# A change to a kernel

A Trainium2 kernel in raw Bass for eight cores. Each change is traced through the code before it is run; then its result is given, and at the end why.

## The inputs

From the reference program:

~~~python
kernel_name = 'mk_adaln_d1_jaxref_2048_7e5292'
~~~

The reference program's inputs, by name, type and shape, before any split over the cores:

~~~text
L0_attn_x: float32 [8, 2048, 2048]
L0_attn_Wq: float32 [2048, 2048]
L0_attn_Wk: float32 [2048, 512]
L0_attn_Wv: float32 [2048, 512]
L0_attn_Wo: float32 [2048, 2048]
L0_ffn_gate_w: float32 [2048, 6144]
L0_ffn_up_w: float32 [2048, 6144]
L0_ffn_down_w: float32 [6144, 2048]
L0_ffn_gate_scale: float32 [6144]
L0_ffn_up_scale: float32 [6144]
L0_ffn_down_scale: float32 [2048]
L0_c: float32 [8, 2048]
L0_wmod: float32 [2048, 12288]
~~~

## The kernel

This version passes the check below. Parts that the changes do not touch are left out, as marked.

~~~python
import math
from contextlib import ExitStack
import numpy as np
import concourse.bass as bass
import concourse.mybir as mybir
from concourse.bass_utils import run_bass_kernel_spmd
F32 = mybir.dt.float32
BF16 = mybir.dt.bfloat16
F8 = mybir.dt.float8e4
AF = mybir.ActivationFunctionType
ALU = mybir.AluOpType
AX = mybir.AxisListType
D = 2048
T = 2048
NK = 16
H, HK, HD = 16, 4, 128
I = 6144
NM = 48
EPS = 1e-5
QSCALE = 1.0 / math.sqrt(HD)
BIG = 1e30
SA, CA, GA_, SB, CB, GB_ = range(6)
_CACHE = {}
MODS = [(v, s) for s in range(4) for v in (SB, CB)]
MOD_STEP = [0, 1, 2, 3, 4, 5, 7, 8]
WB_SEQ = [["wv"] + [("m",) + MODS[i] for i in range(6)] + ["wq2"]
          + [("m", GA_, s) for s in range(4)],
          ["wk", "wq1"] + [("m",) + MODS[i] for i in (6, 7)] + ["wq3"]]
def attention_plan():
    plan = [[] for _ in range(262)]
    def put(tiles, first, slots):
        n = 16 * len(tiles)
        for i in range(n):
            sl = plan[first + i * slots // n]
            tile, kc = tiles[i // 16], i % 16
            if sl and sl[-1][0] == tile:
                sl[-1][2] = kc + 1
            else:
                sl.append([tile, kc, kc + 1])
    for j in range(15):
        tiles = [("q", j + 1, r) for r in range(4)]
        if j in MOD_STEP:
            tiles.append(("m",) + MODS[MOD_STEP.index(j)])
        if j == 12:
            tiles.insert(2, ("m", GA_, 0))
        if j == 13:
            tiles.insert(1, ("m", GA_, 1))
        if j == 14:
            tiles.insert(0, ("m", GA_, 2))
        put(tiles, 16 * j, 16)
    put([("m", GA_, 3)] + [("wo", t) for t in range(4)], 240, 20)
    return plan
PLAN = attention_plan()
def dense_order():
    order = [("m", CA, s) for s in range(4)]
    order += [("v", tc) for tc in range(8)]
    order += [("k", tt, kh) for tt in range(2) for kh in range(4)]
    order += [("v", tc) for tc in range(8, 16)]
    for i in range(8):
        order += [("k", 2 + i // 4, i % 4), ("sa", i)]
    order += [("b", 0), ("b", 1)]
    order += [("q", 0, r) for r in range(4)]
    for sl in PLAN:
        order += [tile for tile, lo, hi in sl if hi == 16]
    order += [("wo", t) for t in range(4, 64)]
    return order
ORDER = dense_order()
IDX = {key: i for i, key in enumerate(ORDER)}
LN1 = ([(b, dc) for s in range(4) for b in range(2) for dc in range(4 * s, 4 * s + 4)]
       + [(b, dc) for b in (2, 3) for dc in range(16)])
LN2_WO = {w0 + i: (16 * b + 2 * i, 16 * b + 2 * i + 2)
          for b, w0 in enumerate((19, 35, 51)) for i in range(8)}
LN2_FF = {2 + i: (48 + 2 * i, 50 + 2 * i) for i in range(8)}
FF_MOD = {52: 0, 62: 1, 72: 2, 82: 3}
DN_LAG = [6 * tc // 8 for tc in range(8)]
NSL = 262
def pos(b):
    return (b + 2) % 4
def key_blocks(qc):
    return min(qc + 1, 5)
def build():
    nc = bass.Bass("TRN2", target_bir_lowering=False)
    stack = ExitStack()
    def dram(name, shape, dtype, kind):
        return nc.dram_tensor(name, shape, dtype, kind=kind).ap()
# ... lines 86 to 90 left out
    wmod = dram("wmod", [D, 6 * D], F32, "ExternalInput")
# ... lines 92 to 98 left out
    mask = dram("mask", [128, 2, 128], F32, "ExternalInput")
# ... lines 100 to 102 left out
    BASE, LIMIT = 16640, 229344
    def sb(name, shape, dtype, off):
        size = int(np.prod(shape[1:])) * mybir.dt.size(dtype)
        assert off % 32 == 0 and off + size <= LIMIT, (name, off, size)
        return nc.alloc_sbuf_tensor_at(name, shape, dtype, offset=off)
    O_S = BASE
    id_bf = sb("id_bf", [128, 128], BF16, O_S)
    s_mask = sb("s_mask", [128, 2, 128], BF16, O_S + 256)
# ... lines 111 to 114 left out
    modc = sb("modc", [128, 4, 16], F32, O_S + 2048)
# ... lines 116 to 124 left out
    bias = sb("bias", [128, 2, 4], F32, O_S + 4256)
    O_C = O_S + 4608
    csib = sb("csib", [128, 16, 128], BF16, O_C)
    wot = sb("wot", [128, 2, 512], F32, O_C)
    O_H = O_C + 4096
    h = sb("h", [128, 4, 16, 512], BF16, O_H)
    wos = sb("wos", [128, 4, 16, 512], BF16, O_H)
    fuse = sb("fuse", [128, NM, 1024], BF16, O_H)
    O_A = O_H + 65536
    at = sb("at", [128, 4, 16, 512], BF16, O_A)
    O_K = O_A + 65536
    kv_at = [(O_A + 16384 * pos(0) + 12288, O_A + 16384 * pos(1) + 12288),
             (O_A + 16384 * pos(2) + 12288, O_A + 16384 * pos(3) + 12288),
             (O_K, O_K + 4096), (O_K + 8192, O_K + 12288)]
    k_fm = [sb("k_fm%d" % g, [128, T], BF16, kv_at[g][0]) for g in range(4)]
    v_tm = [sb("v_tm%d" % g, [128, 16, 128], BF16, kv_at[g][1]) for g in range(4)]
    gu8 = sb("gu8", [128, 2, 2, 16, 512], F8, O_A + 32768)
    ga_b = sb("ga_b", [128, D], F32, O_K)
    gb_b = sb("gb_b", [128, D], F32, O_K)
    ds_b = sb("ds_b", [128, 4, 512], F32, O_K + 8192)
    yx = sb("yx", [128, 2, 512], F32, O_K + 8192)
    yt = sb("yt", [128, 2, 512], F32, O_K + 12288)
    O_B = O_K + 16384
    wb = sb("wb", [128, 2, 16, 512], BF16, O_B)
    x1c = [sb("x1c%d" % i, [128, D], F32, off) for i, off in
           enumerate((O_B + 16384, O_B + 24576, O_K + 8192))]
    ws = sb("ws", [128, 16, 512], BF16, O_B + 16384)
    O_Q = O_B + 32768
    q_fm = sb("q_fm", [128, 2, 4, 512], BF16, O_Q)
    s_p = sb("s_p", [128, 3, 640], BF16, O_Q + 8192)
    s_pt = sb("s_pt", [128, 2, 5, 4, 128], BF16, O_Q + 12032)
    h2st = sb("h2st", [128, 3, 512], BF16, O_Q + 16384)
    sy = sb("sy", [128, 2, 512], BF16, O_Q + 19456)
    h2b = [sb("h2b0", [128, 16, 512], BF16, O_B),
           sb("h2b1", [128, 16, 512], BF16, O_Q)]
    wa = [sb("wa0", [128, 16, 512], BF16, O_Q),
          sb("wa1", [128, 16, 512], BF16, O_H + 49152)]
    sah = sb("sah", [128, 2, 16, 256], BF16, O_Q)
    xs = [sb("xs%d" % i, [128, D], F32, O_A + 16384 * i + 4096) for i in range(2)]
    wq0 = [sb("wq0%d" % i, [128, 8, 512], BF16, O_A + 16384 * i + 4096)
           for i in range(2)]
    xh_at = [O_A + 16384 * (2 + i // 3) + 4096 * (i % 3) for i in range(6)]
    xh_at += [O_A, O_A + 16384]
    xh1 = [sb("xh1%d" % i, [128, D], BF16, xh_at[i]) for i in range(8)]
    sarep = sb("sarep", [128, 16, 128], BF16, O_A + 32768 + 4096)
    xh2 = [sb("xh2%d" % b, [128, 4, D], BF16, off) for b, off in
           enumerate((O_Q, O_A + 32768, O_A + 49152, O_A))]
# ... lines 172 to 176 left out
    PSf = nc.alloc_psum_tensor("PSf", [128, 4096], F32)
    def bank(i, w=512):
        return PSf[:, 512 * i:512 * i + w]
    def sem(name):
        return stack.enter_context(nc.semaphore(name))
    d_c = sem("d_c")
    d_k = sem("d_k")
    d_x = [sem("d_x%d" % i) for i in range(2)]
    d_wa = [sem("d_wa%d" % i) for i in range(2)]
    d_sah = [sem("d_sah%d" % i) for i in range(2)]
    d_wq0 = sem("d_wq0")
    d_wb = [sem("d_wb%d" % i) for i in range(2)]
    d_wo = [sem("d_wo%d" % i) for i in range(4)]
    d_ws = sem("d_ws")
    d_xr = [sem("d_xr%d" % i) for i in range(3)]
# ... lines 192 to 206 left out
    ln_mm = sem("ln_mm")
    ln_ea = sem("ln_ea")
    ln_ed = sem("ln_ed")
    l2_mm = sem("l2_mm")
    l2_ev = sem("l2_ev")
    mod_c = sem("mod_c")
    sa_rep = sem("sa_rep")
    bias_c = sem("bias_c")
    hs_a = sem("hs_a")
    hs_d = sem("hs_d")
    hs_p = sem("hs_p")
    kb_d = sem("kb_d")
    kb_p = sem("kb_p")
    dt_mm = sem("dt_mm")
    dt_fr = [sem("dt_fr%d" % i) for i in range(2)]
    at_qk = sem("at_qk")
    at_mx = sem("at_mx")
# ... lines 224 to 241 left out
    dn_y = sem("dn_y")
    def slab(w, c0, n=512):
        return w[:, c0:c0 + n].rearrange("(c p) n -> p c n", p=128)
    def done(*tile):
        return IDX[tile] + 1
    def landed(*what):
        key = what[0] if len(what) == 1 else what
        for slot in range(2):
            if key in WB_SEQ[slot]:
                return slot, 16 * (WB_SEQ[slot].index(key) + 1)
    def x1_landed(e):
        e.wait_ge(d_x1[0], 96)
        e.wait_ge(d_x1[1], 80)
        e.wait_ge(d_x1[2], 80)
    def sync_program(e):
# ... lines 257 to 263 left out
        def load_x(tc):
            e.dma_start(x1c[tc % 3][:, :], xin[tc * 128:(tc + 1) * 128, :]
                        ).then_inc(d_xr[tc % 3], 16)
        def store_h2(i):
            e.wait_ge(l2_ev, i + 1)
            i -= 32
            e.dma_start(h2s[:, i // 16, i % 16, :],
                        h2st[:, i % 3, :]).then_inc(d_hs[i % 3], 16)
        e.wait_ge(dt_mm, done("q", 15, 3))
        load_x(0)
        load_x(1)
# ... lines 275 to 305 left out
            def load_yx(t):
                g = 32 * f + t
                s, tok = t // 8, f * 1024 + t % 8 * 128
                if g >= 2:
                    e.wait_ge(dn_y, g - 1)
                e.dma_start(yx[:, g % 2, :],
                            x1s[tok:tok + 128, s * 512:(s + 1) * 512]
                            ).then_inc(d_yx[g % 2], 16)
# ... lines 314 to 321 left out
                if t + 2 < 32:
                    load_yx(t + 2)
        e.wait_ge(d_y[0], 512)
        e.wait_ge(d_y[1], 512)
    def gpsimd_program(e):
        e.dma_start(id_bf[:, :], ident).then_inc(d_k, 16)
        e.dma_start(s_mask[:, :, :], mask).then_inc(d_k, 16)
        def load_ca(s):
            if s >= 2:
                e.wait_ge(dt_mm, done("m", CA, s - 2))
            e.dma_start(wa[s % 2][:, :, :], slab(wmod, CA * D + s * 512)
                        ).then_inc(d_wa[s % 2], 16)
        def load_sa(i):
            if i < 2:
                e.wait_ge(dt_mm, done("m", CA, 2))
            else:
                e.wait_ge(dt_mm, done("sa", i - 2))
            e.dma_start(sah[:, i % 2, :, :], slab(wmod, SA * D + i * 256, 256)
                        ).then_inc(d_sah[i % 2], 16)
        def load_wb(slot, w, c0):
            e.dma_start(wb[:, slot, :, :], slab(w, c0)).then_inc(d_wb[slot], 16)
        def load_mod(v, s):
            load_wb(landed("m", v, s)[0], wmod, v * D + s * 512)
        load_ca(0)
        load_ca(1)
        load_wb(0, wv, 0)
        load_ca(2)
        load_ca(3)
        load_wb(1, wk, 0)
        for i in range(6):
            load_sa(i)
        e.wait_ge(ln_xh, 16)
        for i in range(2):
            e.dma_start(wq0[i][:, :, :], wq[1024 * i:1024 * (i + 1), 0:512]
                        .rearrange("(c p) n -> p c n", p=128)).then_inc(d_wq0, 16)
        load_sa(6)
        load_sa(7)
        e.wait_ge(bias_c, 2)
        load_mod(*MODS[0])
        load_wb(1, wq, 512)
        for b in range(1, 4):
            for dc in range(16):
                e.tensor_scalar(h[:, b, dc, :], h[:, b, dc, :],
                                modc[:, 0, dc:dc + 1], None, ALU.add
                                ).then_inc(hs_p, 1)
            e.tensor_scalar(k_fm[b][:, :], k_fm[b][:, :], bias[:, 1, b:b + 1], None,
                            ALU.add).then_inc(kb_p, 1)
        for i in range(1, 3):
            e.wait_ge(dt_mm, done("m", *MODS[i - 1]))
            load_mod(*MODS[i])
        for i in range(3, 6):
            e.wait_ge(dt_mm, done("m", *MODS[i - 1]))
            load_mod(*MODS[i])
        e.wait_ge(dt_mm, done("m", *MODS[5]))
        load_wb(0, wq, 1024)
        e.wait_ge(dt_mm, done("q", 7, 3))
        load_mod(*MODS[6])
        e.wait_ge(dt_mm, done("m", *MODS[6]))
        load_mod(*MODS[7])
        e.wait_ge(dt_mm, done("m", *MODS[7]))
        load_wb(1, wq, 1536)
        for s in range(4):
            if s == 0:
                e.wait_ge(dt_mm, done("q", 11, 3))
            else:
                e.wait_ge(dt_mm, done("m", GA_, s - 1))
            load_mod(GA_, s)
            e.wait_ge(dt_mm, done("q", 12 + s, 3))
            e.dma_start(wos[:, s, :, :], slab(wo, s * 512)).then_inc(d_wo[s], 16)
        def load_gu(n):
            p = n % 12
            e.dma_start(gu8[:, n % 2, 0, :, :], slab(gw, p * 512)).then_inc(
                d_gu[n % 2], 16)
            e.dma_start(gu8[:, n % 2, 1, :, :], slab(uw, p * 512)).then_inc(
                d_gu[n % 2], 16)
        def load_d8(n):
            s, pc = n % 24 // 6, n % 6
            o = n - 8
            if o >= 0:
                if o % 6 == 5:
                    e.wait_ge(dn_mm, 8 * (o // 6 + 1))
                else:
                    e.wait_ge(dn_pc, 5 * (o // 6) + o % 6 + 1)
            e.dma_start(d8[n % 8][:, :, :],
                        dw[pc * 1024:(pc + 1) * 1024, s * 512:(s + 1) * 512]
                        .rearrange("(c p) n -> p c n", p=128)).then_inc(
                            d_d8[n % 8], 16)
        def load_gb(s):
            e.dma_start(ws[:, :, :], slab(wmod, GB_ * D + s * 512)).then_inc(d_ws, 16)
        e.wait_ge(l2_mm, 32)
        load_gu(0)
# ... lines 413 to 440 left out
    def tensor_program(e):
        def four(dst, chunks, dc):
            for c in range(4):
                mm = e.transpose(dst.bitcast(BF16)[:, c * 128:(c + 1) * 128],
                                 chunks[c][:, dc * 128:(dc + 1) * 128], id_bf[:, :])
            return mm
        def ln1_tile(L):
            b, dc = LN1[L]
            if dc == 0:
                e.wait_ge(ln_xh, 4 * (b + 1))
            if L >= 4:
                e.wait_ge(ln_ea if L % 2 == 0 else ln_ed, L // 2 - 1)
            k = b % 2 * 4
            four(bank(L % 4), xh1[k:k + 4], dc).then_inc(ln_mm, 1)
        def ln2_tile(i, base):
            b, dc = i // 16, i % 16
            if dc == 0:
                e.wait_ge(ln_xh, 20 + 4 * b)
            if i >= 4:
                e.wait_ge(l2_ev, i - 3)
            four(bank(base + i % 4), [xh2[b][:, c, :] for c in range(4)], dc
                 ).then_inc(l2_mm, 1)
        def dense(tile, lo=0, hi=16):
            t = IDX[tile]
            out = bank(6 + t % 2)
            if lo == 0 and t >= 2:
                e.wait_ge(dt_fr[t % 2], t // 2)
            if tile[0] == "m" and tile[1] == CA:
                s = tile[2]
                e.wait_ge(d_wa[s % 2], 16 * (s // 2 + 1))
                for kc in range(16):
                    mm = e.matmul(out, csib[:, kc, :], wa[s % 2][:, kc, :],
                                  start=(kc == 0), stop=(kc == 15))
            elif tile[0] == "m":
                slot, count = landed(*tile)
                if lo == 0:
                    e.wait_ge(d_wb[slot], count)
                for kc in range(lo, hi):
                    mm = e.matmul(out, csib[:, kc, :], wb[:, slot, kc, :],
                                  start=(kc == 0), stop=(kc == 15))
            elif tile[0] == "sa":
# ... lines 482 to 487 left out
            elif tile[0] == "b":
                for kc in range(16):
                    mm = e.matmul(out, sarep[:, kc, :], wb[:, tile[1], kc, :],
                                  start=(kc == 0), stop=(kc == 15))
            elif tile[0] == "v":
                tc = tile[1]
                if tc == 0:
                    e.wait_ge(d_wb[0], 16)
                if tc % 4 == 0:
                    e.wait_ge(ln_ea, 8 * max(tc // 4 + 1, 2))
                    e.wait_ge(ln_ed, 8 * max(tc // 4 + 1, 2))
                for kc in range(16):
                    mm = e.matmul(out, h[:, tc // 4, kc,
                                         tc % 4 * 128:(tc % 4 + 1) * 128],
                                  wb[:, 0, kc, :],
                                  start=(kc == 0), stop=(kc == 15))
            elif tile[0] == "k":
                tt, kh = tile[1:]
                if tile == ("k", 0, 0):
                    e.wait_ge(d_wb[1], 16)
# ... lines 508 to 511 left out
            elif tile[0] == "q":
                j, r = tile[1:]
                g, tt = j // 4, j % 4
                if lo == 0 and r == 0:
                    if j == 0:
                        e.wait_ge(d_wq0, 32)
                        e.wait_ge(hs_a, 8)
                        e.wait_ge(hs_d, 8)
                    elif g == 0:
                        e.wait_ge(hs_p, 16 * tt)
                    elif tt == 0:
                        slot, count = landed("wq%d" % g)
                        e.wait_ge(d_wb[slot], count)
                for kc in range(lo, hi):
                    w = wq0[kc // 8][:, kc % 8, :] if g == 0 else wb[:, g % 2, kc, :]
                    mm = e.matmul(out, w[:, r * 128:(r + 1) * 128], h[:, tt, kc, :],
                                  start=(kc == 0), stop=(kc == 15))
            else:
# ... lines 530 to 534 left out
                for kc in range(lo, hi):
                    mm = e.matmul(out, at[:, pos(tc // 4), kc,
                                          tc % 4 * 128:(tc % 4 + 1) * 128],
                                  wos[:, s, kc, :],
                                  start=(kc == 0), stop=(kc == 15))
            if hi == 16:
                mm.then_inc(dt_mm, 1)
        e.wait_ge(d_k, 32)
        e.wait_ge(c_rep, 1)
        for s in range(4):
            dense(("m", CA, s))
            for L in range(8 * s, 8 * s + 8):
                ln1_tile(L)
        for tc in range(8):
            dense(("v", tc))
        for i in range(8):
            dense(("k", i // 4, i % 4))
            ln1_tile(32 + 2 * i)
            ln1_tile(33 + 2 * i)
        for tc in range(8, 12):
            dense(("v", tc))
            for L in range(16 + 4 * tc, 20 + 4 * tc):
                ln1_tile(L)
        for tc in range(12, 16):
            dense(("v", tc))
        for i in range(8):
            dense(("k", 2 + i // 4, i % 4))
            dense(("sa", i))
        e.wait_ge(sa_rep, 1)
        for i in range(2):
            dense(("b", i))
        for r in range(4):
            dense(("q", 0, r))
        for m in range(NSL):
            todo = PLAN[m]
            if m < 256:
                j, r = m // 16, m % 4
                g, qc = j // 4, m // 4 % 16
                if m % 16 < 4:
                    q = IDX["q", j, r]
                    e.wait_ge(dt_fr[q % 2], q // 2 + 1)
                if m == 0:
                    e.wait_ge(kb_d, 1)
                    e.wait_ge(ln_ea, 32)
                    e.wait_ge(ln_ed, 32)
                elif m % 64 == 0:
                    e.wait_ge(kb_p, g)
                if m >= 2:
                    e.wait_ge(at_ex, m - 1)
                nb = key_blocks(qc)
                c0 = qc - nb + 1
                o = m % 2 * 1024
                ql = q_fm[:, j % 2, r, qc % 4 * 128:(qc % 4 + 1) * 128]
# ... lines 588 to 603 left out
            if 2 <= m < 258:
# ... lines 605 to 609 left out
                for b in range(nb):
                    mm = e.transpose(
                        bank(4).bitcast(BF16)[:, b * 128:(b + 1) * 128],
                        s_p[:, it % 3, b * 128:(b + 1) * 128], id_bf[:, :])
                mm.then_inc(at_tr, 1)
            for part in todo[1:]:
                dense(*part)
            if m >= 6 and (m - 6) % 4 == 0 and m - 6 < 256:
                k = (m - 6) // 4
                g, qc = k // 16, k % 16
                nb = key_blocks(qc)
                e.wait_ge(at_te, 4 * (k + 1))
                if k >= 1:
                    e.wait_ge(at_ae, k)
                for b in range(nb):
                    mm = e.matmul(
                        bank(5), v_tm[g][:, qc - nb + 1 + b, :],
                        s_pt[:, k % 2, b, :, :].rearrange("p a b -> p (a b)"),
                        start=(b == 0), stop=(b == nb - 1))
                mm.then_inc(at_av, 1)
        for w in range(4, 64):
            dense(("wo", w))
            if w in LN2_WO:
                for i in range(*LN2_WO[w]):
                    ln2_tile(i, 0)
        for f in range(2):
            for u in range(96):
# ... lines 637 to 648 left out
                for kc in range(16):
                    mm = e.matmul(bank(g % 2 * 2),
                                  gu8[:, p % 2, 0, kc, mi * 128:(mi + 1) * 128],
                                  h2b[tt][:, kc, :],
                                  start=(kc == 0), stop=(kc == 15))
                mm.then_inc(gg_mm, 1)
                if g >= 2:
                    e.wait_ge(gu_fu, g - 1)
                for kc in range(16):
                    mm = e.matmul(bank(g % 2 * 2 + 1),
                                  gu8[:, p % 2, 1, kc, mi * 128:(mi + 1) * 128],
                                  h2b[tt][:, kc, :],
                                  start=(kc == 0), stop=(kc == 15))
                mm.then_inc(gu_mm, 1)
                if f == 0 and u in LN2_FF:
                    for i in range(*LN2_FF[u]):
# ... lines 665 to 668 left out
                if f == 0 and u in FF_MOD:
# ... lines 670 to 673 left out
                    for kc in range(16):
                        mm = e.matmul(bank(4 + s), csib[:, kc, :], ws[:, kc, :],
                                      start=(kc == 0), stop=(kc == 15))
                    mm.then_inc(gb_mm, 1)
            for rnd in range(24 + DN_LAG[7]):
                for tc in range(8):
# ... lines 680 to 698 left out
                    if pc == 5:
                        mm.then_inc(dn_mm, 1)
                    elif tc == 7:
                        mm.then_inc(dn_pc, 1)
    def vector_program(e):
        own = [0]
        def mark(ins):
            own[0] += 1
            ins.then_inc(dv, 1)
        def settle():
            e.wait_ge(dv, own[0])
        def spread(n):
            settle()
            mark(e.bn_aggr(mv[:, n, :], bn[:, n % 2, :]))
            settle()
            e.tensor_scalar(vare[:, n:n + 1], mv[:, n, 1:2], EPS, None,
                            ALU.add).then_inc(ln_var, 1)
        def stats(n, tile):
            for i in range(4):
                mark(e.bn_stats(bn[:, n % 2, 6 * i:6 * i + 6],
                                tile[:, 512 * i:512 * (i + 1)]))
            spread(n)
        def inverse(n):
            e.wait_ge(ln_sd, n + 1)
            mark(e.reciprocal(rstd[:, n:n + 1], sd[:, n:n + 1]))
            settle()
        def ln1_chunk(n):
            if n < 16:
                e.wait_ge(d_x[n % 2], 16 * (n // 2 + 1))
                stats(n, xs[n % 2])
        def ln1_normal(n):
            inverse(n)
            if n in (8, 12):
                e.wait_ge(ln_mm, 28 + (n - 8))
            e.tensor_scalar(xh1[n % 8][:, :], xs[n % 2][:, :], mv[:, n, 0:1],
                            rstd[:, n:n + 1], ALU.subtract,
                            ALU.mult).then_inc(ln_xh, 1)
        def ln1_evict(L):
            b, dc = LN1[L]
            e.wait_ge(ln_mm, L + 1)
            e.tensor_scalar(h[:, b, dc, :], bank(L % 4).bitcast(BF16)[:, 0:512],
                            modc[:, 1, dc:dc + 1], None, ALU.mult
                            ).then_inc(ln_ed, 1)
        def diagonals(t, dst, n):
            e.wait_ge(dt_mm, t + 1)
            eye = id_bf[:, :].unsqueeze(1).broadcast_to([128, 2, 128])
            for i in range(n // 2):
                settle()
                mark(e.tensor_tensor(
                    junk[:, :, :], bank(6 + t % 2)[:, i * 256:(i + 1) * 256]
                    .rearrange("p (a b) -> p a b", a=2), eye, ALU.mult))
                settle()
                ins = e.tensor_reduce(dst[:, 2 * i:2 * i + 2], junk[:, :, :], AX.X,
                                      ALU.add)
                if i < n // 2 - 1:
                    mark(ins)
            ins.then_inc(dt_fr[t % 2], 1)
            e.wait_ge(dt_fr[t % 2], t // 2 + 1)
        def mod_columns(t, v, s):
            row = {SA: 0, CA: 1, SB: 2, CB: 3}[v]
            dst = modc[:, row, 4 * s:4 * s + 4]
            diagonals(t, dst, 4)
            if v in (CA, CB):
                e.tensor_scalar(dst, dst, 1.0, None, ALU.add).then_inc(mod_c, 1)
        def replicate(dst, src, sig):
            for kc in range(16):
                ins = e.tensor_scalar(dst[:, kc, :], id_bf[:, :], 0.0,
                                      src[:, kc:kc + 1], ALU.mult, ALU.add)
            ins.then_inc(sig, 1)
        e.wait_ge(c_sil, 1)
        e.wait_ge(d_c, 32)
        e.wait_ge(d_k, 32)
        replicate(csib, csil, c_rep)
        ln1_chunk(0)
        for n in range(8):
            if n < 7:
                ln1_chunk(n + 1)
            ln1_normal(n)
        for s in range(4):
            mod_columns(IDX["m", CA, s], CA, s)
            e.wait_ge(mod_c, 1 + s)
            for L in range(8 * s + 1, 8 * s + 8, 2):
                ln1_evict(L)
        ln1_chunk(8)
        for n in range(8, 16):
            ln1_chunk(n + 1)
            ln1_normal(n)
        for L in range(33, 64, 2):
            ln1_evict(L)
        for i in range(8):
            diagonals(IDX["sa", i], modc[:, 0, 2 * i:2 * i + 2], 2)
        replicate(sarep, modc[:, 0, :], sa_rep)
        for dc in range(1, 16, 2):
            e.tensor_scalar(h[:, 0, dc, :], h[:, 0, dc, :], modc[:, 0, dc:dc + 1],
                            None, ALU.add).then_inc(hs_d, 1)
        for i in range(2):
            diagonals(IDX["b", i], bias[:, i, :], 4)
            e.sem_inc(bias_c, 1)
        e.tensor_scalar(k_fm[0][:, :], k_fm[0][:, :], bias[:, 1, 0:1], None,
                        ALU.add).then_inc(kb_d, 1)
        def q_evict(j, r):
            t = IDX["q", j, r]
            e.wait_ge(dt_mm, t + 1)
            e.tensor_scalar(q_fm[:, j % 2, r, :], bank(6 + t % 2), -QSCALE, None,
                            ALU.mult).then_inc(dt_fr[t % 2], 1)
        def gate_row(dst, src, sg):
            settle()
            mark(e.tensor_scalar(sg, src, 0.0, 2.0, ALU.is_ge, ALU.mult))
            settle()
            return e.scalar_tensor_tensor(dst, sg, 1.0, src, ALU.subtract, ALU.mult)
        def ga_evict(t, s):
            e.wait_ge(dt_mm, t + 1)
            dst = ga_b[:, s * 512:(s + 1) * 512]
            for half in range(2):
# ... lines 813 to 819 left out
                else:
                    ins.then_inc(dt_fr[t % 2], 1)
                    e.wait_ge(dt_fr[t % 2], t // 2 + 1)
                mark(e.tensor_scalar(part, part, 0.25, None, ALU.max))
# ... lines 824 to 828 left out
                else:
                    ins.then_inc(ga_ok, 1)
        def wo_evict(w):
            tc, s = w // 4, w % 4
            t = IDX["wo", w]
            x1 = x1c[tc % 3][:, s * 512:(s + 1) * 512]
            if w < 4:
                e.wait_ge(ga_ok, s + 1)
            e.wait_ge(dt_mm, t + 1)
            e.tensor_tensor(wot[:, w % 2, :], bank(6 + t % 2),
                            ga_b[:, s * 512:(s + 1) * 512],
                            ALU.mult).then_inc(dt_fr[t % 2], 1)
            e.wait_ge(dt_fr[t % 2], t // 2 + 1)
            if s == 0:
                e.wait_ge(d_xr[tc % 3], 16 * (tc // 3 + 1))
            e.tensor_tensor(x1, wot[:, w % 2, :], x1, ALU.add).then_inc(wo_x1, 1)
            e.wait_ge(wo_x1, w + 1)
            mark(e.bn_stats(bn[:, tc % 2, 6 * s:6 * s + 6], x1))
            if s == 3:
                spread(16 + tc)
        def ln2_scale(n):
            inverse(n)
            e.tensor_scalar(nmr[:, n:n + 1], mv[:, n, 0:1], rstd[:, n:n + 1], -1.0,
                            ALU.mult, ALU.mult).then_inc(ln_rs, 1)
        for r in range(4):
            q_evict(0, r)
        for m in range(NSL):
            if m < 256:
                w = 128 * key_blocks(m // 4 % 16)
                e.wait_ge(at_qk, m + 1)
                e.tensor_reduce(negmax[:, m % 2:m % 2 + 1],
                                PSf[:, m % 2 * 1024:m % 2 * 1024 + w], AX.X,
                                ALU.min).then_inc(at_mx, 1)
            if 1 <= m < 257:
# ... lines 863 to 871 left out
            if m >= 7 and (m - 7) % 4 == 0 and m - 7 < 256:
# ... lines 873 to 875 left out
                e.tensor_scalar(
                    at[:, pos(qc // 4), 4 * g:4 * g + 4,
                       qc % 4 * 128:(qc % 4 + 1) * 128],
                    bank(5).rearrange("p (a b) -> p a b", a=4),
                    bias[:, 0, g:g + 1], None, ALU.add).then_inc(at_ae, 1)
            for tile, lo, hi in PLAN[m]:
                if hi < 16:
# ... lines 883 to 897 left out
        for f in range(2):
# ... lines 899 to 920 left out
            for t in range(32):
# ... lines 922 to 931 left out
                e.tensor_tensor(yt[:, g % 2, :], yt[:, g % 2, :], yx[:, g % 2, :],
                                ALU.add).then_inc(dn_y, 1)
    def scalar_program(e):
        def root(n):
            e.wait_ge(ln_var, n + 1)
            e.sqrt(sd[:, n:n + 1], vare[:, n:n + 1]).then_inc(ln_sd, 1)
        def ln1_evict(L):
            b, dc = LN1[L]
            e.wait_ge(ln_mm, L + 1)
            e.activation(h[:, b, dc, :], bank(L % 4).bitcast(BF16)[:, 0:512],
                         AF.Identity, bias=0.0,
                         scale=modc[:, 1, dc:dc + 1]).then_inc(ln_ea, 1)
        def ln2_normal(n):
            e.wait_ge(ln_rs, n - 15)
            e.activation(xh2[n // 4 - 4][:, n % 4, :], x1c[(n - 16) % 3][:, :],
                         AF.Identity, bias=nmr[:, n:n + 1],
                         scale=rstd[:, n:n + 1]).then_inc(ln_xh, 1)
        def ln2_evict(i, base):
            b, dc = i // 16, i % 16
# ... lines 951 to 953 left out
            else:
                k = i - 32
                dst = h2st[:, k % 3, :]
                if k >= 3:
                    e.wait_ge(d_hs[k % 3], 16 * (k // 3))
            e.activation(dst, bank(base + i % 4).bitcast(BF16)[:, 0:512],
                         AF.Identity, bias=modc[:, 2, dc:dc + 1],
                         scale=modc[:, 3, dc:dc + 1]).then_inc(l2_ev, 1)
        def v_evict(tc):
            t = IDX["v", tc]
            e.wait_ge(dt_mm, t + 1)
            for g in range(4):
                ins = e.copy(v_tm[g][:, tc, :],
                             bank(6 + t % 2)[:, g * 128:(g + 1) * 128])
            ins.then_inc(dt_fr[t % 2], 1)
        def k_evict(tt, kh):
            t = IDX["k", tt, kh]
            e.wait_ge(dt_mm, t + 1)
            e.copy(k_fm[kh][:, tt * 512:(tt + 1) * 512],
                   bank(6 + t % 2)).then_inc(dt_fr[t % 2], 1)
        e.wait_ge(d_c, 32)
        e.activation(csil[:, :], cvec[:, :], AF.Silu, bias=0.0,
                     scale=1.0).then_inc(c_sil, 1)
        for n in range(8):
            root(n)
        for s in range(4):
            e.wait_ge(mod_c, 1 + s)
            for L in range(8 * s, 8 * s + 8, 2):
                ln1_evict(L)
        for tc in range(8):
            v_evict(tc)
            root(8 + tc)
        for i in range(8):
            k_evict(i // 4, i % 4)
            ln1_evict(32 + 2 * i)
        for tc in range(8, 12):
            v_evict(tc)
            ln1_evict(16 + 4 * tc)
            ln1_evict(18 + 4 * tc)
        for tc in range(12, 16):
            v_evict(tc)
        for i in range(8):
            k_evict(2 + i // 4, i % 4)
        e.wait_ge(sa_rep, 1)
        for dc in range(0, 16, 2):
            e.activation(h[:, 0, dc, :], h[:, 0, dc, :], AF.Identity,
                         bias=modc[:, 0, dc:dc + 1], scale=1.0).then_inc(hs_a, 1)
        for m in range(258):
            if m >= 2:
                it = m - 2
                quad = it // 4
                nb = key_blocks(quad % 16)
                e.wait_ge(at_tr, it + 1)
                if it % 4 == 0 and quad >= 2:
                    e.wait_ge(at_av, quad - 1)
                e.copy(s_pt[:, quad % 2, 0:nb, it % 4, :],
                       bank(4).bitcast(BF16)[:, 0:128 * nb].rearrange(
                           "p (a b) -> p a b", a=nb)).then_inc(at_te, 1)
            if m < 256:
                w = 128 * key_blocks(m // 4 % 16)
# ... lines 1014 to 1031 left out
        for f in range(2):
            for u in range(96):
# ... lines 1034 to 1038 left out
                e.activation(sy[:, g % 2, :], bank(g % 2 * 2), AF.Silu, bias=0.0,
                             scale=gsus[:, m:m + 1]).then_inc(gu_si, 1)
                if f == 0 and u in LN2_FF:
                    for i in range(*LN2_FF[u]):
# ... lines 1043 to 1051 left out
def _host_consts():
    i = np.arange(128)[:, None]
    j = np.arange(128)[None, :]
    mask = np.zeros((128, 2, 128), np.float32)
    mask[:, 0, :] = np.where(j > i, 0.0, BIG)
    mask[:, 1, :] = np.where(j <= i, 0.0, BIG)
    return mask, np.eye(128, dtype=np.float32)
# ... lines 1059 to 1061 left out
    mask, ident = _host_consts()
# ... lines 1063 to 1091 left out
~~~

## The check

Each version is built for the chip and then run in the instruction-level simulator with its race detector on. The run must end, and the outputs must be finite and agree with the reference within bounds. A version can fail by a data race, a semaphore race, a deadlock, NaN or inf, wrong values, a read of memory that it has not written, or a refusal by the build. The simulator fills memory that was never written with NaN and refuses most reads of bytes that still belong to an earlier tile.

## Change 1, to the kernel above

~~~diff
--- before.py
+++ after.py
@@ -51,13 +51,18 @@
     put([("m", GA_, 3)] + [("wo", t) for t in range(4)], 240, 20)
     return plan
 PLAN = attention_plan()
+HEAD = ([("k", tt, kh) for tt in range(2) for kh in range(4)]
+        + [("v", tc) for tc in range(8, 16)]
+        + [("k", tt, kh) for tt in range(2, 4) for kh in range(4)])
+SA_BEHIND = {("k", 0, 3): 0, ("k", 1, 1): 1, ("k", 1, 3): 2, ("v", 9): 3,
+             ("v", 11): 4, ("v", 14): 5, ("k", 2, 1): 6, ("k", 3, 1): 7}
 def dense_order():
     order = [("m", CA, s) for s in range(4)]
     order += [("v", tc) for tc in range(8)]
-    order += [("k", tt, kh) for tt in range(2) for kh in range(4)]
-    order += [("v", tc) for tc in range(8, 16)]
-    for i in range(8):
-        order += [("k", 2 + i // 4, i % 4), ("sa", i)]
+    for tile in HEAD:
+        order.append(tile)
+        if tile in SA_BEHIND:
+            order.append(("sa", SA_BEHIND[tile]))
     order += [("b", 0), ("b", 1)]
     order += [("q", 0, r) for r in range(4)]
     for sl in PLAN:
@@ -66,8 +71,7 @@
     return order
 ORDER = dense_order()
 IDX = {key: i for i, key in enumerate(ORDER)}
-LN1 = ([(b, dc) for s in range(4) for b in range(2) for dc in range(4 * s, 4 * s + 4)]
-       + [(b, dc) for b in (2, 3) for dc in range(16)])
+LN1 = [(b, dc) for b in range(4) for dc in range(16)]
 LN2_WO = {w0 + i: (16 * b + 2 * i, 16 * b + 2 * i + 2)
           for b, w0 in enumerate((19, 35, 51)) for i in range(8)}
 LN2_FF = {2 + i: (48 + 2 * i, 50 + 2 * i) for i in range(8)}
@@ -133,11 +137,11 @@
     O_A = O_H + 65536
     at = sb("at", [128, 4, 16, 512], BF16, O_A)
     O_K = O_A + 65536
-    kv_at = [(O_A + 16384 * pos(0) + 12288, O_A + 16384 * pos(1) + 12288),
-             (O_A + 16384 * pos(2) + 12288, O_A + 16384 * pos(3) + 12288),
-             (O_K, O_K + 4096), (O_K + 8192, O_K + 12288)]
+    kv_at = [(O_A + 45056, O_A + 12288), (O_A + 61440, O_A + 28672),
+             (O_K + 4096, O_K), (O_K + 12288, O_K + 8192)]
     k_fm = [sb("k_fm%d" % g, [128, T], BF16, kv_at[g][0]) for g in range(4)]
-    v_tm = [sb("v_tm%d" % g, [128, 16, 128], BF16, kv_at[g][1]) for g in range(4)]
+    v_two = [sb("v_two0", [128, 2, 8192], BF16, O_A + 12288),
+             sb("v_two1", [128, 2, 4096], BF16, O_K)]
     gu8 = sb("gu8", [128, 2, 2, 16, 512], F8, O_A + 32768)
     ga_b = sb("ga_b", [128, D], F32, O_K)
     gb_b = sb("gb_b", [128, D], F32, O_K)
@@ -157,8 +161,8 @@
     sy = sb("sy", [128, 2, 512], BF16, O_Q + 19456)
     h2b = [sb("h2b0", [128, 16, 512], BF16, O_B),
            sb("h2b1", [128, 16, 512], BF16, O_Q)]
-    wa = [sb("wa0", [128, 16, 512], BF16, O_Q),
-          sb("wa1", [128, 16, 512], BF16, O_H + 49152)]
+    wa = [sb("wa%d" % i, [128, 16, 512], BF16, off) for i, off in
+          enumerate((O_Q, O_H + 49152, O_H + 32768, O_K))]
     sah = sb("sah", [128, 2, 16, 256], BF16, O_Q)
     xs = [sb("xs%d" % i, [128, D], F32, O_A + 16384 * i + 4096) for i in range(2)]
     wq0 = [sb("wq0%d" % i, [128, 8, 512], BF16, O_A + 16384 * i + 4096)
@@ -181,8 +185,9 @@
         return stack.enter_context(nc.semaphore(name))
     d_c = sem("d_c")
     d_k = sem("d_k")
+    d_m = sem("d_m")
     d_x = [sem("d_x%d" % i) for i in range(2)]
-    d_wa = [sem("d_wa%d" % i) for i in range(2)]
+    d_wa = [sem("d_wa%d" % i) for i in range(4)]
     d_sah = [sem("d_sah%d" % i) for i in range(2)]
     d_wq0 = sem("d_wq0")
     d_wb = [sem("d_wb%d" % i) for i in range(2)]
@@ -212,9 +217,7 @@
     mod_c = sem("mod_c")
     sa_rep = sem("sa_rep")
     bias_c = sem("bias_c")
-    hs_a = sem("hs_a")
     hs_d = sem("hs_d")
-    hs_p = sem("hs_p")
     kb_d = sem("kb_d")
     kb_p = sem("kb_p")
     dt_mm = sem("dt_mm")
@@ -325,15 +328,13 @@
         e.wait_ge(d_y[1], 512)
     def gpsimd_program(e):
         e.dma_start(id_bf[:, :], ident).then_inc(d_k, 16)
-        e.dma_start(s_mask[:, :, :], mask).then_inc(d_k, 16)
+        e.dma_start(s_mask[:, :, :], mask).then_inc(d_m, 16)
         def load_ca(s):
-            if s >= 2:
-                e.wait_ge(dt_mm, done("m", CA, s - 2))
-            e.dma_start(wa[s % 2][:, :, :], slab(wmod, CA * D + s * 512)
-                        ).then_inc(d_wa[s % 2], 16)
+            e.dma_start(wa[s][:, :, :], slab(wmod, CA * D + s * 512)
+                        ).then_inc(d_wa[s], 16)
         def load_sa(i):
             if i < 2:
-                e.wait_ge(dt_mm, done("m", CA, 2))
+                e.wait_ge(dt_mm, done("m", CA, 0))
             else:
                 e.wait_ge(dt_mm, done("sa", i - 2))
             e.dma_start(sah[:, i % 2, :, :], slab(wmod, SA * D + i * 256, 256)
@@ -342,29 +343,23 @@
             e.dma_start(wb[:, slot, :, :], slab(w, c0)).then_inc(d_wb[slot], 16)
         def load_mod(v, s):
             load_wb(landed("m", v, s)[0], wmod, v * D + s * 512)
-        load_ca(0)
-        load_ca(1)
+        for s in range(4):
+            load_ca(s)
         load_wb(0, wv, 0)
-        load_ca(2)
-        load_ca(3)
         load_wb(1, wk, 0)
-        for i in range(6):
+        for i in range(5):
             load_sa(i)
         e.wait_ge(ln_xh, 16)
         for i in range(2):
             e.dma_start(wq0[i][:, :, :], wq[1024 * i:1024 * (i + 1), 0:512]
                         .rearrange("(c p) n -> p c n", p=128)).then_inc(d_wq0, 16)
-        load_sa(6)
-        load_sa(7)
+        for i in range(5, 8):
+            load_sa(i)
         e.wait_ge(bias_c, 2)
         load_mod(*MODS[0])
         load_wb(1, wq, 512)
-        for b in range(1, 4):
-            for dc in range(16):
-                e.tensor_scalar(h[:, b, dc, :], h[:, b, dc, :],
-                                modc[:, 0, dc:dc + 1], None, ALU.add
-                                ).then_inc(hs_p, 1)
-            e.tensor_scalar(k_fm[b][:, :], k_fm[b][:, :], bias[:, 1, b:b + 1], None,
+        for g in range(1, 4):
+            e.tensor_scalar(k_fm[g][:, :], k_fm[g][:, :], bias[:, 1, g:g + 1], None,
                             ALU.add).then_inc(kb_p, 1)
         for i in range(1, 3):
             e.wait_ge(dt_mm, done("m", *MODS[i - 1]))
@@ -467,9 +462,9 @@
                 e.wait_ge(dt_fr[t % 2], t // 2)
             if tile[0] == "m" and tile[1] == CA:
                 s = tile[2]
-                e.wait_ge(d_wa[s % 2], 16 * (s // 2 + 1))
+                e.wait_ge(d_wa[s], 16)
                 for kc in range(16):
-                    mm = e.matmul(out, csib[:, kc, :], wa[s % 2][:, kc, :],
+                    mm = e.matmul(out, csib[:, kc, :], wa[s][:, kc, :],
                                   start=(kc == 0), stop=(kc == 15))
             elif tile[0] == "m":
                 slot, count = landed(*tile)
@@ -494,8 +489,8 @@
                 if tc == 0:
                     e.wait_ge(d_wb[0], 16)
                 if tc % 4 == 0:
-                    e.wait_ge(ln_ea, 8 * max(tc // 4 + 1, 2))
-                    e.wait_ge(ln_ed, 8 * max(tc // 4 + 1, 2))
+                    e.wait_ge(ln_ea, 8 * (tc // 4 + 1))
+                    e.wait_ge(ln_ed, 8 * (tc // 4 + 1))
                 for kc in range(16):
                     mm = e.matmul(out, h[:, tc // 4, kc,
                                          tc % 4 * 128:(tc % 4 + 1) * 128],
@@ -515,10 +510,8 @@
                 if lo == 0 and r == 0:
                     if j == 0:
                         e.wait_ge(d_wq0, 32)
-                        e.wait_ge(hs_a, 8)
-                        e.wait_ge(hs_d, 8)
-                    elif g == 0:
-                        e.wait_ge(hs_p, 16 * tt)
+                    if g == 0:
+                        e.wait_ge(hs_d, 16 * (tt + 1))
                     elif tt == 0:
                         slot, count = landed("wq%d" % g)
                         e.wait_ge(d_wb[slot], count)
@@ -539,27 +532,28 @@
                                   start=(kc == 0), stop=(kc == 15))
             if hi == 16:
                 mm.then_inc(dt_mm, 1)
-        e.wait_ge(d_k, 32)
+        e.wait_ge(d_k, 16)
         e.wait_ge(c_rep, 1)
-        for s in range(4):
+        dense(("m", CA, 0))
+        for s in range(1, 4):
             dense(("m", CA, s))
-            for L in range(8 * s, 8 * s + 8):
-                ln1_tile(L)
+            for L in range(8 if s == 1 else 4):
+                ln1_tile(L if s == 1 else 4 * s + L)
         for tc in range(8):
             dense(("v", tc))
-        for i in range(8):
-            dense(("k", i // 4, i % 4))
-            ln1_tile(32 + 2 * i)
-            ln1_tile(33 + 2 * i)
-        for tc in range(8, 12):
-            dense(("v", tc))
-            for L in range(16 + 4 * tc, 20 + 4 * tc):
-                ln1_tile(L)
-        for tc in range(12, 16):
-            dense(("v", tc))
-        for i in range(8):
-            dense(("k", 2 + i // 4, i % 4))
-            dense(("sa", i))
+            if tc < 4:
+                for L in range(16 + 4 * tc, 20 + 4 * tc):
+                    ln1_tile(L)
+        for tile in HEAD:
+            dense(tile)
+            if tile in SA_BEHIND:
+                dense(("sa", SA_BEHIND[tile]))
+            if tile[:2] == ("k", 1):
+                for L in range(32 + 4 * tile[2], 36 + 4 * tile[2]):
+                    ln1_tile(L)
+            if tile[0] == "v" and tile[1] < 12:
+                for L in range(16 + 4 * tile[1], 20 + 4 * tile[1]):
+                    ln1_tile(L)
         e.wait_ge(sa_rep, 1)
         for i in range(2):
             dense(("b", i))
@@ -575,6 +569,7 @@
                     e.wait_ge(dt_fr[q % 2], q // 2 + 1)
                 if m == 0:
                     e.wait_ge(kb_d, 1)
+                    e.wait_ge(d_m, 16)
                     e.wait_ge(ln_ea, 32)
                     e.wait_ge(ln_ed, 32)
                 elif m % 64 == 0:
@@ -618,12 +613,14 @@
                 k = (m - 6) // 4
                 g, qc = k // 16, k % 16
                 nb = key_blocks(qc)
+                c0 = qc - nb + 1
                 e.wait_ge(at_te, 4 * (k + 1))
                 if k >= 1:
                     e.wait_ge(at_ae, k)
                 for b in range(nb):
                     mm = e.matmul(
-                        bank(5), v_tm[g][:, qc - nb + 1 + b, :],
+                        bank(5), v_two[g // 2][:, g % 2, (c0 + b) * 128:
+                                          (c0 + b + 1) * 128],
                         s_pt[:, k % 2, b, :, :].rearrange("p a b -> p (a b)"),
                         start=(b == 0), stop=(b == nb - 1))
                 mm.then_inc(at_av, 1)
@@ -729,7 +726,7 @@
         def ln1_normal(n):
             inverse(n)
             if n in (8, 12):
-                e.wait_ge(ln_mm, 28 + (n - 8))
+                e.wait_ge(ln_mm, 16 if n == 8 else 32)
             e.tensor_scalar(xh1[n % 8][:, :], xs[n % 2][:, :], mv[:, n, 0:1],
                             rstd[:, n:n + 1], ALU.subtract,
                             ALU.mult).then_inc(ln_xh, 1)
@@ -767,30 +764,47 @@
             ins.then_inc(sig, 1)
         e.wait_ge(c_sil, 1)
         e.wait_ge(d_c, 32)
-        e.wait_ge(d_k, 32)
+        e.wait_ge(d_k, 16)
         replicate(csib, csil, c_rep)
         ln1_chunk(0)
-        for n in range(8):
-            if n < 7:
-                ln1_chunk(n + 1)
+        for n in range(4):
+            ln1_chunk(n + 1)
             ln1_normal(n)
-        for s in range(4):
+        for s in range(2):
+            mod_columns(IDX["m", CA, s], CA, s)
+        e.wait_ge(mod_c, 2)
+        for L in range(1, 8, 2):
+            ln1_evict(L)
+        for n in range(4, 8):
+            ln1_chunk(n + 1)
+            ln1_normal(n)
+        for s in range(2, 4):
             mod_columns(IDX["m", CA, s], CA, s)
             e.wait_ge(mod_c, 1 + s)
-            for L in range(8 * s + 1, 8 * s + 8, 2):
+            for L in range(4 * s + 1, 4 * s + 4, 2):
                 ln1_evict(L)
-        ln1_chunk(8)
+        for L in range(17, 32, 2):
+            ln1_evict(L)
         for n in range(8, 16):
             ln1_chunk(n + 1)
             ln1_normal(n)
-        for L in range(33, 64, 2):
-            ln1_evict(L)
-        for i in range(8):
+        def sa_columns(i):
             diagonals(IDX["sa", i], modc[:, 0, 2 * i:2 * i + 2], 2)
+        for tile in HEAD:
+            if tile in SA_BEHIND:
+                sa_columns(SA_BEHIND[tile])
+            if tile[:2] == ("k", 1):
+                for L in range(33 + 4 * tile[2], 36 + 4 * tile[2], 2):
+                    ln1_evict(L)
+            if tile[0] == "v" and tile[1] < 12:
+                for L in range(17 + 4 * tile[1], 20 + 4 * tile[1], 2):
+                    ln1_evict(L)
         replicate(sarep, modc[:, 0, :], sa_rep)
-        for dc in range(1, 16, 2):
-            e.tensor_scalar(h[:, 0, dc, :], h[:, 0, dc, :], modc[:, 0, dc:dc + 1],
+        def shift(b, dc):
+            e.tensor_scalar(h[:, b, dc, :], h[:, b, dc, :], modc[:, 0, dc:dc + 1],
                             None, ALU.add).then_inc(hs_d, 1)
+        for dc in range(16):
+            shift(0, dc)
         for i in range(2):
             diagonals(IDX["b", i], bias[:, i, :], 4)
             e.sem_inc(bias_c, 1)
@@ -851,8 +865,12 @@
             e.tensor_scalar(nmr[:, n:n + 1], mv[:, n, 0:1], rstd[:, n:n + 1], -1.0,
                             ALU.mult, ALU.mult).then_inc(ln_rs, 1)
         for r in range(4):
+            for dc in range(4 * r, 4 * r + 4):
+                shift(1, dc)
             q_evict(0, r)
         for m in range(NSL):
+            if m < 32:
+                shift(2 + m // 16, m % 16)
             if m < 256:
                 w = 128 * key_blocks(m // 4 % 16)
                 e.wait_ge(at_qk, m + 1)
@@ -962,9 +980,10 @@
         def v_evict(tc):
             t = IDX["v", tc]
             e.wait_ge(dt_mm, t + 1)
-            for g in range(4):
-                ins = e.copy(v_tm[g][:, tc, :],
-                             bank(6 + t % 2)[:, g * 128:(g + 1) * 128])
+            for i in range(2):
+                ins = e.copy(v_two[i][:, :, tc * 128:(tc + 1) * 128],
+                             bank(6 + t % 2)[:, i * 256:(i + 1) * 256]
+                             .rearrange("p (a b) -> p a b", a=2))
             ins.then_inc(dt_fr[t % 2], 1)
         def k_evict(tt, kh):
             t = IDX["k", tt, kh]
@@ -974,30 +993,37 @@
         e.wait_ge(d_c, 32)
         e.activation(csil[:, :], cvec[:, :], AF.Silu, bias=0.0,
                      scale=1.0).then_inc(c_sil, 1)
-        for n in range(8):
+        for n in range(4):
             root(n)
-        for s in range(4):
+        e.wait_ge(mod_c, 2)
+        for L in range(0, 8, 2):
+            ln1_evict(L)
+        for n in range(4, 8):
+            root(n)
+        for s in range(2, 4):
             e.wait_ge(mod_c, 1 + s)
-            for L in range(8 * s, 8 * s + 8, 2):
+            for L in range(4 * s, 4 * s + 4, 2):
                 ln1_evict(L)
         for tc in range(8):
             v_evict(tc)
-            root(8 + tc)
-        for i in range(8):
-            k_evict(i // 4, i % 4)
-            ln1_evict(32 + 2 * i)
-        for tc in range(8, 12):
-            v_evict(tc)
-            ln1_evict(16 + 4 * tc)
-            ln1_evict(18 + 4 * tc)
-        for tc in range(12, 16):
-            v_evict(tc)
-        for i in range(8):
-            k_evict(2 + i // 4, i % 4)
-        e.wait_ge(sa_rep, 1)
-        for dc in range(0, 16, 2):
-            e.activation(h[:, 0, dc, :], h[:, 0, dc, :], AF.Identity,
-                         bias=modc[:, 0, dc:dc + 1], scale=1.0).then_inc(hs_a, 1)
+            if tc < 4:
+                ln1_evict(16 + 4 * tc)
+                ln1_evict(18 + 4 * tc)
+            if tc % 2 == 0:
+                root(8 + tc // 2)
+        for tile in HEAD:
+            if tile[0] == "v":
+                v_evict(tile[1])
+                if tile[1] < 12:
+                    ln1_evict(16 + 4 * tile[1])
+                    ln1_evict(18 + 4 * tile[1])
+                continue
+            k_evict(*tile[1:])
+            if tile[1] == 0:
+                root(12 + tile[2])
+            if tile[1] == 1:
+                ln1_evict(32 + 4 * tile[2])
+                ln1_evict(34 + 4 * tile[2])
         for m in range(258):
             if m >= 2:
                 it = m - 2
~~~

### Trace

1. The hunks in order:
- `HEAD`/`SA_BEHIND` reorder the dense tiles; `LN1` becomes block-major.
- `kv_at` moves k and v; `v_tm` becomes `v_two`; `wa` gets four buffers.
- `d_m` is added, `d_wa` becomes four, `hs_a`/`hs_p` go.
- gpsimd loads are reordered and its h shift removed.
- Tensor: CA, v, q waits, the head loop, a `d_m` wait and the `v_two` read.
- Vector: LN1 order, sa columns, and `shift` for all four blocks.
- Scalar: two v copies, with roots and evictions reordered.

2. Does the order list match the tensor stream? After 4 CA and 8 v tiles, both walk `HEAD` and put sa behind the same tile: k(0,0..3) = 12..15, sa0 = 16, k(1,0) = 17, k(1,1) = 18, sa1 = 19. All eight `SA_BEHIND` keys are in `HEAD`. The total is unchanged (24 + 8), so every later parity stays.

3. Bytes of the new homes. `v_two0` has a row step of 8192 × 2 = 16384 bytes, so the used parts are O_A+12288..16384 and O_A+28672..32768. `k_fm0` is O_A+45056..49152 and `k_fm1` O_A+61440..65536. Buffers `xs` (4096..12288, 20480..28672) and `xh1` (32768..45056, 49152..61440, 0..4096, 16384..20480) miss them all. `v_two1` uses O_K..4096 and O_K+8192..12288; k sits at O_K+4096 and O_K+12288. Each head pair occupies the same byte set as before. `at` writes of group 3 land at 12288 within each 16384 block, after groups 0 and 1 are spent.

4. Do the extra `wa` buffers collide? `wa[2]` lies on h[2] and `wa[1]` on h[3]; their first eviction is L=32, after `ln_mm` 33, which the tensor engine issues long after CA3. `wa[3]` at O_K is overwritten by `v_evict(0)`, which waits `dt_mm` 5, past CA3. `wa[0]` is overlaid by `sah`: `e.wait_ge(dt_mm, done("m", CA, 0))` now suffices, because only CA0 reads it. Each `d_wa[s]` gets one load, and the wait is 16.

5. Split constants: `id_bf` alone raises `d_k` to 16, and tensor and vector wait for 16. The mask raises `d_m`, waited at m == 0. The printed lines show no other reader of `s_mask`; the score lines are left out.

6. First LN1 trips. Vector does normals 0..3, CA columns 0 and 1, then L 1,3,5,7. Scalar waits `mod_c` 2, then L 0..6; those use dc 0..7, which CA0 and CA1 fill. The tensor engine issues CA0, CA1, tiles 0..7 (`ln_xh` 4), CA2, 8..11, CA3, 12..15. Scalar roots 4..7 follow L6, so normal 4 waits for them, but vector has already issued its L 1..7. There is no cycle.

7. Middle trips: are roots 8..15 late? They come after v0, v2, v4, v6 and k(0,0..3). Vector has evicted its odd L 17..31 before normal 8, so v4's `ln_ed` 16 is met; scalar's even ones, the last behind v3, meet `ln_ea` 16. Normal 11 needs root 11 after v6; normal 12 needs `ln_mm` 32 (tiles behind v3) and root 12 after k(0,0); normal 15 needs root 15 after k(0,3). None of those tiles itself waits for a normal beyond 7; through scalar's roots some need later normals, but only ones earlier than those they release. The first tile that itself waits for one is L=32 behind k(1,0), at `ln_xh` 12. k(1,1), t = 18, waits for sa0's diagonals, which vector reaches after normal 15. The chain advances.

8. Are the `xh1` reuse thresholds right? Normal 8 overwrites `xh1[0]`, which b=0 read through L 0..15: `ln_mm` 16. Normal 12 overwrites `xh1[4]`, read through L 16..31: 32. Exact. Waits at v8 and v12 become 24 and 32, covering h[2] and h[3]; v0 needs 8 for block 0.

9. Head eviction order. Behind k(1,1) tensor does sa1, then 36..39; vector does sa1, then 37, 39; scalar does k(1,1), 36, 38. Behind v9: sa3 then 52..55, with vector 53, 55 and scalar 52, 54. Even L remain scalar on banks 0 and 2, odd vector on 1 and 3. Dense uses 6 and 7, guarded by `dt_fr`.

10. Can mixed engines on one `dt_fr` parity confuse a count? Tile t is issued after `dt_fr[t%2] >= t // 2`, and its evictor waits `dt_mm` t+1. So increments of one parity are strictly chained; value t//2+1 can come only from tile t. Closed by `if lo == 0 and t >= 2:` and its wait.

11. gpsimd order: sa2 waits sa0, sa4 waits sa2 behind k(1,3); then `ln_xh` 16, wq0, sa5..7. sa5 waits sa3 behind v9. Normals up to 15 depend on no sa tile beyond what has loaded, so `ln_xh` 16 arrives. wq0 overlays `xs`, dead at 16.

12. The riskiest question: does `shift` touch h before its unshifted readers finish? shift(0) follows sa7's diagonals, so `dt_mm` is past k(3,1); h[0]'s readers v0..3 and k(0,·) are earlier. shift(1) follows b1, after k(1,·). shift(2) and shift(3) follow `q_evict(0,3)`, past all k. Scalar's even slices are ordered through tensor's `ln_ea` 32 wait at v12 and then `dt_mm`; vector's own odd ones likewise through `ln_ed`. The Trainium skill warns that same-engine read-after-write on VectorE needs a semaphore; this chain supplies one, and `diagonals` ends by waiting for its modc write.

13. Readers of shifted h: q(j) for j 0..3 waits `hs_d` 16(j+1). q(1), in m 0..15, needs 32, issued before the loop. q(2), from m = 16, needs 48; vector issues shift(2,15) at m = 15 ahead of its `at_qk` wait. q(3), from m = 32, needs 64, finished at m = 31. No cycle, and g ≥ 1 comes after j = 3.

14. k bias on gpsimd: `bias_c` 2 implies b1 was issued, which waited for k(3,3)'s eviction two tiles earlier. The `v_two` copy has matching [128,2,128] shapes, reading PSUM on ScalarE, which the skill allows. The read `v_two[g // 2][:, g % 2, ...]` is [128,128]. `c0` is recomputed on each m < 256. `sarep` overlays `xh1[1]`, whose last reader L47 precedes sa7.

15. Weighing: every place closes. Riskiest is the in-place h shift, closed by `e.wait_ge(hs_d, 16 * (tt + 1))` together with the `dt_mm` waits before it. What remains is the left-out code, notably other users of the mask. The forecast is a pass.

Verdict before the run: it passes the check (chance of passing: 84 in 100).

### Result

The version passed the check.

## Why change 1 passed

A near version read memory that it had not written, or went out of bounds:

~~~text
RuntimeError: Attempt to read data for sbuf tensor v_tm0_70 (id: 33) accessed memory that's potentially conflicting with
  - v_two0_74 (line 111, 
~~~

From that version to this one:

~~~diff
--- before.py
+++ after.py
@@ -141,5 +141,4 @@
              (O_K + 4096, O_K), (O_K + 12288, O_K + 8192)]
     k_fm = [sb("k_fm%d" % g, [128, T], BF16, kv_at[g][0]) for g in range(4)]
-    v_tm = [sb("v_tm%d" % g, [128, 16, 128], BF16, kv_at[g][1]) for g in range(4)]
     v_two = [sb("v_two0", [128, 2, 8192], BF16, O_A + 12288),
              sb("v_two1", [128, 2, 4096], BF16, O_K)]
@@ -615,4 +614,5 @@
                 g, qc = k // 16, k % 16
                 nb = key_blocks(qc)
+                c0 = qc - nb + 1
                 e.wait_ge(at_te, 4 * (k + 1))
                 if k >= 1:
@@ -620,5 +620,6 @@
                 for b in range(nb):
                     mm = e.matmul(
-                        bank(5), v_tm[g][:, qc - nb + 1 + b, :],
+                        bank(5), v_two[g // 2][:, g % 2, (c0 + b) * 128:
+                                          (c0 + b + 1) * 128],
                         s_pt[:, k % 2, b, :, :].rearrange("p a b -> p (a b)"),
                         start=(b == 0), stop=(b == nb - 1))
~~~

The easiest place to break is V's move from four tensors to two. `v_evict` writes all V through `v_two[i][:, :, tc * 128:(tc + 1) * 128]`. The AV matmul reads `v_two[g // 2][:, g % 2, (c0 + b) * 128: (c0 + b + 1) * 128]` with its own `c0 = qc - nb + 1`, so each block is read under the name that wrote it, and no `v_tm` is left.

The near version kept the `v_tm` allocation and read `v_tm[g][:, qc - nb + 1 + b, :]`. Its message names the pair: a read for `v_tm0_70` met memory of `v_two0_74`. The addresses agree: `v_tm0` would start at O_A+12288, as `v_two0` does, with blocks 256 bytes apart; heads 1, 2 and 3 fall at O_A+28672, O_K and O_K+8192, which are `v_two` halves too. The deciding rule is the check's and the message's: bytes written under one tensor may, for most reads, this matmul's among them, not be read under an overlapping one. The same matmul and semaphores would likely read the right bytes on a chip (not run). In the kernel before change 1, writer and reader both used `v_tm`.

The in-place shift holds too: each block's V and K matmuls finish first, and `e.wait_ge(hs_d, 16 * (tt + 1))` holds the Q matmuls until the block's 16 shifts are done.

The trace in hindsight. Steps 3 and 14 decided it: the byte homes, the copy shapes and the `v_two` read. Step 14 did not spell out that writer and reader must share the name, which the near version broke.

Two small slips. Step 6, "normal 4 waits for them": `inverse(4)` waits `ln_sd` 5, so only roots 0 to 4; roots 5 to 7 are not needed. Step 8, "become 24 and 32": the old `8 * max(tc // 4 + 1, 2)` already gave 24 and 32 at v8 and v12; only v0 changes, 16 to 8.

Step 5 rested on left-out lines for other readers of the mask; the pass settles that doubt, and the order doubts of steps 7, 11 and 13, for the simulator only.

To carry over. When a change merges several buffers into one tensor at the same addresses, check that each read goes through the tensor handle that wrote the bytes, with its index recomputed, and that the old handle is gone.
